# A change to a kernel

A Trainium2 kernel in raw Bass. Each change is traced through the code before it is run; then its result is given, and at the end why.

## The inputs

From the reference program:

~~~python
kernel_name = 'mk_adaln_ffn_d1_seqx_r4_637a3e'
_drawn_inputs = setup_inputs
def setup_inputs(seed: int=0):
    np.random.seed(seed)
    _w = jnp.asarray
    def _rec_inputs():
        import jax
        import jax.numpy as jnp
        _rk = jax.random.key(seed)
        x = -0.000125 + 0.9999 * jax.random.normal(jax.random.fold_in(_rk, 1), (32, 64, 256), jnp.float32)
        _lenS = 64 - jax.random.randint(jax.random.fold_in(_rk, 7), (32,), 0, max(1, 64 // 4) + 1, jnp.int32)
        _lenS2 = 64 - jax.random.randint(jax.random.fold_in(_rk, 8), (32,), 0, max(1, 64 // 4) + 1, jnp.int32)
        cond_1024 = jax.random.uniform(jax.random.fold_in(_rk, 11), (32, 256), jnp.float32, 0.0, 0.999927)
        return (x, cond_1024)
    x, cond_1024 = _rec_inputs()
    def _L0_cond_setup():
        import jax, jax.numpy as jnp
        import numpy as np
        DT = 0.001
        key = jax.random.key(seed)
        k1, k2 = jax.random.split(key)
        inputs = jax.random.normal(k1, (16, 512, 256), dtype=jnp.float32)
        initial_state = jax.random.uniform(k2, (16, 256), dtype=jnp.float32)
        return {'inputs': inputs, 'initial_state': initial_state}
    _L0_cond_all = _L0_cond_setup()
    _L0_cond_in = {k: v for k, v in _L0_cond_all.items() if k in ()}
    del _L0_cond_all
    def _L0_ffn_setup():
        import jax, jax.numpy as jnp
        import numpy as np
        HID, FFN, E, K = (256, 1024, 8, 2)
        CAP_FACTOR = 1.25
        key = jax.random.key(seed)
        k1, k2, k3, k4 = jax.random.split(key, 4)
        B, T = (4, 512)
        x = jax.random.normal(k1, (B, T, HID), dtype=jnp.float32)
        router_w = jax.random.normal(k2, (E, HID), dtype=jnp.float32) * 0.02
        w1 = jax.random.normal(k3, (E, HID, FFN), dtype=jnp.float32) * 0.02
        w2 = jax.random.normal(k4, (E, FFN, HID), dtype=jnp.float32) * 0.02
        return {'x': x, 'router_w': router_w, 'w1': w1, 'w2': w2}
    _L0_ffn_all = _L0_ffn_setup()
    _L0_ffn_in = {k: v for k, v in _L0_ffn_all.items() if k in ('router_w', 'w1', 'w2')}
    del _L0_ffn_all
    return {'x': x, 'cond_1024': cond_1024, 'L0_ffn_router_w': _L0_ffn_in['router_w'], 'L0_ffn_w1': _L0_ffn_in['w1'], 'L0_ffn_w2': _L0_ffn_in['w2']}
def setup_inputs(seed=0):
    import zlib
    import numpy as np
    out = dict(_drawn_inputs(seed))
    spreads = {}
    factors = {}
    for name, (base, spread) in spreads.items():
        noise = np.random.default_rng([zlib.crc32(name.encode()), seed]).standard_normal(out[name].shape)
        drawn = base * np.exp(spread * noise) if base else spread * noise
        out[name] = jnp.asarray(drawn.astype(out[name].dtype))
    for name, factor in factors.items():
        out[name] = (out[name] * factor).astype(out[name].dtype)
    return out
~~~

## The kernel

This version passes the check below. Parts that the changes do not touch are left out, as marked.

~~~python
from contextlib import ExitStack
import concourse.bass as bass
import numpy as np
from concourse import mybir
F32 = mybir.dt.float32
F32R = mybir.dt.float32r
BF16 = mybir.dt.bfloat16
I32 = mybir.dt.int32
U32 = mybir.dt.uint32
ALU = mybir.AluOpType
ACT = mybir.ActivationFunctionType
AX_X = mybir.AxisListType.X
P = 128
DT = np.float32(0.001)
SPIKE = float(np.float32(1.0) / DT)
TOP_K = 2
CAP_FACTOR = 1.25
HALF_ULP = 2.0 ** -25
RUN_MAX = 0.49
FAR = 4096.0
def adaln_ffn_kernel(nc, x, cond, router_w, w1, w2, out):
    B, T, H = x.shape
    E, _, FFN = w1.shape
    N = B * T
    TILES = N // P
    BPT = P // T
    KC = H // P
    FC = FFN // P
    CAP = max(1, int(CAP_FACTOR * N / E * TOP_K))
    ST = 2
    SLOTS = ST * P
    PAIRS = P
    EVENTS = P
    JM = 8
    D = E // 2
    INFO = PAIRS + JM + 2
    X_MAX = RUN_MAX / (T * float(DT)) - 0.05
    PARTS = ((0, 10), (10, TILES))
    WARM_START = 8
    WARM = (3, 3, 1)
    POOL_TILES = 1
    XG = TILES // 2
    GW = 2 * H
# ... lines 44 to 47 left out
    with ExitStack() as ctx:
        def sb(name, shape, dt=F32):
            return ctx.enter_context(nc.sbuf_tensor(name, shape, dt))
        def psum(name, shape, dt=F32):
            return ctx.enter_context(nc.psum_tensor(name, shape, dt))
        def sem(name):
            return ctx.enter_context(nc.semaphore(name))
# ... lines 55 to 84 left out
        RING = 4
        rate = sb("rate", [P, RING, 2, H])
        theta_tok = sb("theta_tok", [P, TILES, H])
        XW = H + 4
# ... lines 89 to 93 left out
        before = sb("before", [P, TILES + 1])
# ... lines 95 to 98 left out
        slot_info = sb("slot_info", [P, ST, 3])
        chan = sb("chan", [P, ST, JM])
        chan_hit = sb("chan_hit", [P, ST, JM])
        hits = sb("hits", [P, ST])
# ... lines 103 to 116 left out
        places = sb("places", [P, ST, 2 * E])
# ... lines 118 to 126 left out
        PI = 4
# ... lines 128 to 140 left out
        WR = 4
# ... lines 142 to 159 left out
        NV = 1 + 1 + ST + 1 + 2 * ST * E
# ... lines 161 to 186 left out
        GQ = 4
        NQ = TILES // GQ
        V = 28
# ... lines 190 to 203 left out
        small_in = sem("small_in")
        x_in = [sem(f"x_in{i}") for i in range(XG)]
        w2_in = [sem(f"w2_in{i}") for i in range(E)]
        copied = sem("copied")
        vec = sem("vec")
        theta_set = sem("theta_set")
        thetas = sem("thetas")
# ... lines 211 to 285 left out
        CUM = [bank[i] for i in range(3)]
        DIF = [bank[3 + i] for i in range(3)]
        TH = [bank[6 + i] for i in range(2)]
# ... lines 289 to 291 left out
        info_ps = bank[6][:, 32:32 + ST * 3].rearrange("p (t i) -> p t i", t=ST)
        keyed_ps = [bank[2 + t][:, 0:H] for t in range(ST)]
        logit_s = bank[4][:, 0:ST * E].rearrange("p (t e) -> p t e", t=ST)
        rank_ps_s = bank[5][:, 0:ST * 2 * E].rearrange("p (t e) -> p t e", t=ST)
# ... lines 296 to 298 left out
        MAP = [bank[i][:, 0:INFO] for i in (0, 1, 6, 7)]
        OUT = [bank[t][:, 0:H] for t in range(ST)]
        HID = [[bank[2], bank[3]], [bank[4], bank[5]]]
        Y = [bank[6][:, 0:H], bank[7][:, 0:H]]
        CH = FC // 2
# ... lines 304 to 311 left out
        def _(sp):
            sp.dma_start(cond3[:, :], cond.unsqueeze(0).to_broadcast([3, B, H])).then_inc(small_in, 16)
            for g in range(XG):
                sp.dma_start(x_sb[:, 2 * g:2 * g + 2, :], x_tiles[:, 2 * g:2 * g + 2, :]).then_inc(x_in[g], 16)
            for e in range(E):
# ... lines 317 to 319 left out
                if e == 1:
                    for g in range(XG):
                        sp.wait_ge(x_in[g], 16)
                    sp.dma_start(out_tiles, x_sb[:, :, :]).then_inc(copied, 16)
# ... lines 324 to 367 left out
            def numbers(out, pattern, base=0, step=0):
                return g.iota(out, pattern, base=base, channel_multiplier=step,
                              allow_small_or_imprecise_dtypes=True)
# ... lines 371 to 375 left out
            g.memset(x_bound[:, :], -X_MAX).then_inc(masks, 1)
            g.memset(before[:, 0:1], 0.0).then_inc(masks, 1)
            numbers(place[:, :], [[1, EVENTS]]).then_inc(masks, 1)
            numbers(eight[:, :], [[1, JM]]).then_inc(masks, 1)
            numbers(part[:, :], [[0, 1]], step=1).then_inc(masks, 1)
            numbers(slot_no[:, :], [[P, ST]], step=1).then_inc(masks, 1)
            numbers(desc[:, :], [[-1, E]], E).then_inc(masks, 1)
            g.memset(first_two[:, :], 0.0).then_inc(consts, 1)
            g.memset(faults[:, 1:2], 0.0).then_inc(masks, 1)
            for e in range(E):
                g.memset(slot_map[:, :, e, INFO - 1:INFO], float(e % 2 * H) - FAR).then_inc(masks, 1)
            pool.wait_ge(consts, 10)
            g.memset(first_two[:, 0:1], 1.0).then_inc(masks, 1)
            g.memset(first_two[:, E + 1:E + 2], 1.0).then_inc(masks, 1)
            pool.wait_ge(slot1_set, 1)
            for k in range(KC):
                g.affine_select(out=key_diag[:, k, :], in_=slot1[:, k * P:(k + 1) * P], compare_op=ALU.is_equal,
                                fill=0.0, base=0, pattern=[[-1, P]], channel_multiplier=1).then_inc(masks, 1)
            for d in range(D):
                g.memset(w1_got[:, d, :], 0.0).then_inc(cleared, 1)
            pool.wait_ge(cleared, D)
            pool.wait_ge(slots_set, 2)
            for j in range(TILES - POOL_TILES, TILES):
                g.tensor_scalar(to_slot[:, j, :], slot1[:, :], slot_of[:, j:j + 1], None, ALU.is_equal).then_inc(slotted2, 1)
            def split_w2(e):
                pool.wait_ge(w2_hi_set, e + 1)
                if e >= 2:
                    pool.wait_ge(y_ready, e - 1)
                g.tensor_tensor(w2_lo[:, e % 2, :, :], w2_sb[:, e % WR, :, :], w2_hi[:, e % 3, :, :],
                                ALU.subtract).then_inc(w2_lo_set[e], 1)
            def map_pairs(e):
                for t in range(ST):
                    ins = g.tensor_scalar(slot_map[:, t, e, 0:PAIRS], slot1[:, 0:PAIRS], pair_at[:, t, e:e + 1],
                                          None, ALU.is_equal)
                ins.then_inc(pairs_mapped, 1)
            def gather(d):
                pool.wait_ge(indexed, d + 1)
                g.indirect_dma_start(
                    out=w1_got[:, d, :], out_offset=None, in_=w1_rows[:, :],
                    in_offset=bass.IndirectOffsetOnAxis(ap=w1_index[:, d:d + 1], axis=0),
                    bounds_check=E * H - 1, oob_is_err=False, compute_op=ALU.bypass).then_inc(w1_in[d], 16)
            split_w2(0)
            pool.wait_ge(pair_at_set, 1)
            for e in range(1, 4):
                map_pairs(e)
            gather(0)
            map_pairs(4)
            map_pairs(5)
            gather(1)
            map_pairs(6)
            map_pairs(7)
            gather(2)
            gather(3)
            split_w2(3)
            split_w2(5)
            pool.wait_ge(copied, 16)
            for t in range(ST):
                pool.wait_ge(out_set, t + 1)
                g.indirect_dma_start(
                    out=out_rows[:, :], out_offset=bass.IndirectOffsetOnAxis(ap=out_index[:, t:t + 1], axis=0),
                    in_=ffn_out[:, t, :], in_offset=None, bounds_check=N - 1, oob_is_err=False,
                    compute_op=ALU.add).then_inc(added, 16)
            pool.wait_ge(added, 16 * ST)
        MASKS = 30
        @block.tensor
        def _(pe):
            def keep_warm(n):
                for _ in range(n):
                    nc.tensor.matmul(bank[2][:, 0:4 * P], ones_b[:, :],
                                     ones_b[:, :].unsqueeze(1).to_broadcast([P, 4, P]), start=True, stop=True)
            def spread_theta(g):
                if g >= 2:
                    pe.wait_ge(theta_out, g - 1)
                for i in range(2):
                    j = 2 * g + i
                    mm = nc.tensor.matmul(TH[g % 2][:, i * H:(i + 1) * H],
                                          spread[:, BPT * j:BPT * (j + 1), :].rearrange("k b t -> k (b t)"),
                                          theta3[:, :], start=True, stop=True)
                mm.then_inc(thetas, 1)
            def cumulate(g):
                pe.wait_ge(rates, g + 1)
                if g >= 3:
                    pe.wait_ge(floored, g - 2)
                nc.tensor.matmul(CUM[g % 3][:, 0:GW], cum_seq[:, :],
                                 rate[:, g % RING, :, :].rearrange("p j c -> p (j c)"),
                                 start=True, stop=True).then_inc(cums, 1)
            def difference(g):
                pe.wait_ge(floored, g + 1)
                if g == 2:
                    pe.wait_ge(router_out, 1)
                if g >= 3:
                    pe.wait_ge(counted, 2 * (g - 2))
                nc.tensor.matmul(DIF[g % 3][:, 0:GW], step_seq[:, :],
                                 floors[:, g % RING, :, :].rearrange("p j c -> p (j c)"),
                                 start=True, stop=True).then_inc(diffs, 1)
            def count_active(part):
                lo, hi = PARTS[part]
                pe.wait_ge(act_set, part + 1)
                pe.wait_ge(masks, MASKS)
                if part == 0:
                    pe.wait_ge(theta_out, XG)
                nc.tensor.matmul(within_ps[:, lo:hi], cum_tile[:, :], active[:, lo:hi], start=True, stop=True)
                nc.tensor.matmul(total_ps_s[:, lo:hi], ones_b[:, :], active[:, lo:hi], start=True, stop=True).then_inc(prefixed, 1)
            pe.wait_ge(ones_set, 1)
            keep_warm(WARM_START)
            pe.wait_ge(few_in, 16)
            pe.wait_ge(masks, 6)
            for k in range(KC):
                mm = nc.tensor.transpose(bank[5][:, k * E:(k + 1) * E], router_rows[:, k * P:(k + 1) * P], ident[0:E, 0:E])
            mm.then_inc(router_t, 1)
            keep_warm(4)
            pe.wait_ge(theta_set, 1)
            spread_theta(0)
            spread_theta(1)
            for g in range(XG):
                cumulate(g)
                if g + 2 < XG:
                    spread_theta(g + 2)
                if g:
                    difference(g - 1)
            count_active(0)
            difference(XG - 1)
            def compact_tile(j):
                if j < TILES - POOL_TILES:
                    pe.wait_ge(slotted, j + 1)
                else:
                    pe.wait_ge(slotted2, j + 1 - (TILES - POOL_TILES))
                for k in range(KC):
                    mm = nc.tensor.matmul(slotsT_ps[k], spikes[:, j, k * P:(k + 1) * P], to_slot[:, j, :],
                                          start=(j == 0), stop=(j == TILES - 1))
                return mm
            for j in range(4):
                compact_tile(j)
            count_active(1)
            for j in range(4, TILES):
                mm = compact_tile(j)
            mm.then_inc(compactT, 1)
            pe.wait_ge(router3_set, 1)
            pe.wait_ge(info_set, len(PARTS))
            def take_info(t):
                for j in range(TILES):
                    mm = nc.tensor.matmul(info_ps[:, t, :], to_slot[:, j, t * P:(t + 1) * P], spikes[:, j, H:H + 3],
                                          start=(j == 0), stop=(j == TILES - 1))
                mm.then_inc(informed, 1)
            take_info(0)
            pe.wait_ge(spikesT_out, 1)
            pe.wait_ge(spikesT_out2, 1)
            for t in range(ST):
                for i, k in ((i, k) for i in range(3) for k in range(KC)):
                    mm = nc.tensor.matmul(logit_s[:, t, :], spikesT[:, k, t * P:(t + 1) * P], router3[:, i, k, :],
                                          start=(i == 0 and k == 0), stop=(i == 2 and k == KC - 1))
            mm.then_inc(logits, 1)
            take_info(1)
            for t in range(ST):
                for k in range(KC):
                    mm = nc.tensor.matmul(keyed_ps[t][:, k * P:(k + 1) * P], spikesT[:, k, t * P:(t + 1) * P],
                                          key_diag[:, k, :], start=True, stop=True)
            mm.then_inc(keyed_mm, 1)
            def count_slots(dst, src):
                for t in range(ST):
                    mm = nc.tensor.matmul(dst[:, t, :], cum_tile[:, :], src[:, t, :], start=True, stop=(t == 0))
                    for before_t in range(t):
                        mm = nc.tensor.matmul(dst[:, t, :], ones_b[:, :], src[:, before_t, :],
                                              start=False, stop=(before_t == t - 1))
                return mm
            pe.wait_ge(chose, TOP_K)
            count_slots(rank_ps_s, chosen).then_inc(ranked, 1)
            nc.tensor.matmul(place_ps[:, 0, :], ones_b[:, :], zeros_b[:, :], start=True, stop=False)
            pe.wait_ge(routes, 1)
            for t in range(ST):
                if t:
                    nc.tensor.matmul(place_ps[:, t, :], ones_b[:, :], routed[:, 0, :], start=True, stop=False)
                for u in range(ST):
                    nc.tensor.matmul(place_ps[:, t, 1::2], ones_b[:, :], routed[:, u, 0::2],
                                     start=False, stop=False, skip_group_check=True)
                mm = nc.tensor.matmul(place_ps[:, t, :], cum_tile[:, :], routed[:, t, :], start=False, stop=True)
            mm.then_inc(placed, 1)
            def make_map(d):
                n = 0
                for e in (2 * d, 2 * d + 1):
                    pe.wait_ge(maps_set, e + 1)
                    if e:
                        pe.wait_ge(pairs_mapped, e)
                    for edge in (from_start, from_end):
                        for t in range(ST):
                            mm = nc.tensor.matmul(MAP[d], edge[:, t, e, :], slot_map[:, t, e, :],
                                                  start=(n == 0), stop=(n == 4 * ST - 1))
                            n += 1
                mm.then_inc(mapped, 1)
            def take_pairs():
                pe.wait_ge(info_set2, 1)
                for e in range(E):
                    for t in range(ST):
                        mm = nc.tensor.matmul(pair_ps[:, e, :], slot_map[:, t, e, 0:PAIRS], pair_info[:, t, :, e],
                                              start=(t == 0), stop=(t == ST - 1))
                mm.then_inc(pair_mm, 1)
            def hidden(d):
                pe.wait_ge(w1_in[d], 16)
                pe.wait_ge(map_out, d + 1)
                for half in range(2):
                    if d >= 2:
                        pe.wait_ge(h_done, 4 * (d - 2) + 2 + half + 1)
                    for i in range(CH):
                        f = half * CH + i
                        mm = nc.tensor.matmul(HID[d % 2][half][:, i * PAIRS:(i + 1) * PAIRS],
                                              w1_got[:, d, f * P:(f + 1) * P], ev_pair[:, d, :], start=True, stop=True)
                    mm.then_inc(h_ready, 1)
            def project(e):
                d = e // 2
                if e >= 2:
                    pe.wait_ge(y_set, e - 1)
                    if e % 2:
                        pe.wait_ge(y_hi_set, d)
                else:
                    pe.wait_ge(map_out, 3 + e)
                pe.wait_ge(w2_hi_set, e + 1)
                for f in range(FC):
                    if f % CH == 0:
                        pe.wait_ge(h_done, 4 * d + f // CH + 1)
                    nc.tensor.matmul(Y[e % 2], hT_hi[:, d % 2, f, :], w2_hi[:, e % 3, f, :],
                                     start=(f == 0), stop=False)
                pe.wait_ge(w2_lo_set[e], 1)
                for f in range(FC):
                    nc.tensor.matmul(Y[e % 2], hT_hi[:, d % 2, f, :], w2_lo[:, e % 2, f, :],
                                     start=False, stop=False)
                for f in range(FC):
                    if f % CH == 0:
                        pe.wait_ge(h_lo_set, 2 * d + f // CH + 1)
                    mm = nc.tensor.matmul(Y[e % 2], hT_lo[:, d % 2, f, :], w2_hi[:, e % 3, f, :],
                                          start=False, stop=(f == FC - 1))
                mm.then_inc(y_ready, 1)
            def combine(d):
                pe.wait_ge(paired, d + 1)
                if d == D - 1:
                    pe.wait_ge(y_set, 2 * d + 2)
                    for t in range(ST):
# ... lines 612 to 682 left out
        def _(act):
            act.dma_start(router_rows[:, :], router_w).then_inc(few_in, 16)
            def take_theta(g):
                act.wait_ge(thetas, g + 1)
                nc.scalar.copy(theta_tok[:, 2 * g:2 * g + 2, :].rearrange("p j c -> p (j c)"), TH[g % 2][:, 0:GW]).then_inc(theta_out, 1)
            def take_spikes(g):
                act.wait_ge(diffs, g + 1)
                for i in range(2):
                    j = 2 * g + i
                    nc.scalar.activation(spikes[:, j, 0:H], DIF[g % 3][:, i * H:(i + 1) * H], ACT.Copy,
                                         accum_out=count[:, j:j + 1]).then_inc(counted, 1)
            for g in range(XG):
                take_theta(g)
                if g >= 3:
                    take_spikes(g - 3)
            for g in range(XG - 3, XG):
                take_spikes(g)
            act.wait_ge(warm_set, 1)
            nc.scalar.activation(warm[:, 1:2], warm[:, 0:1], ACT.Exp).then_inc(warmed, 1)
            def round_w2(e):
                act.wait_ge(w2_in[e], 16)
                if e >= 3:
                    act.wait_ge(y_ready, e - 2)
                nc.scalar.copy(w2_hi[:, e % 3, :, :], w2_sb[:, e % WR, :, :]).then_inc(w2_hi_set, 1)
            def take_map(d):
                act.wait_ge(info_out, d + 1)
                nc.scalar.copy(ev_pair[:, d, :], MAP[d][:, 0:PAIRS]).then_inc(map_out, 1)
            def gelu(d):
                if d >= 2:
                    act.wait_ge(y_ready, 2 * (d - 1))
                for dst in (hT_hi, hT):
                    for half in range(2):
                        act.wait_ge(h_ready, 2 * d + half + 1)
                        nc.scalar.activation(dst[:, d % 2, half * CH:(half + 1) * CH, :].rearrange("p f n -> p (f n)"),
                                             HID[d % 2][half][:, 0:CH * PAIRS], ACT.Gelu, scale=SPIKE).then_inc(h_done, 1)
# ... lines 718 to 721 left out
            act.wait_ge(shift_set, 1)
            nc.scalar.activation(expo[:, :, :], shifted[:, :, :], ACT.Exp).then_inc(exps, 1)
            act.wait_ge(warmed, 1)
            nc.scalar.activation(warm[:, 2:3], warm[:, 0:1], ACT.Gelu).then_inc(warmed, 1)
            round_w2(2)
            act.wait_ge(informed, ST)
            act.wait_ge(masks, MASKS)
            nc.scalar.activation(to_slot[:, :, :].rearrange("p j s -> p (j s)"), x_sb[:, :, :].rearrange("p j c -> p (j c)"),
                                 ACT.Relu, bias=x_bound[:, 0:1], accum_out=faults[:, 0:1]).then_inc(x_seen, 1)
            for d in range(D - 1):
                take_map(d)
            gelu(0)
            round_w2(3)
            take_map(D - 1)
            gelu(1)
            round_w2(4)
            round_w2(5)
            gelu(2)
            round_w2(6)
            round_w2(7)
            gelu(3)
            for t in range(ST):
                act.wait_ge(combined, ST * (D - 1) + t + 1)
                nc.scalar.copy(ffn_out[:, t, :], OUT[t]).then_inc(out_set, 1)
            act.wait_ge(added, 16 * ST)
            act.wait_ge(verdict_set, 1)
            with act.If(act.value_load(verdict[0:1, 0:1]) != P * NV):
                act.sem_inc(h_act, 1)
                with act.Fori(0, TILES) as j:
                    act.wait_ge(g_max, j + 1)
                    nc.scalar.activation(g_e[:, :], logit, ACT.Exp, bias=g_one[:, 1:2]).then_inc(g_exps, 1)
                with act.Fori(0, E * NQ) as step:
                    for f in range(FC):
                        act.wait_ge(h_mm, step * FC + f + 1)
                        if f == 0:
                            act.wait_ge(y_mm, step + 1)
                        nc.scalar.activation(g_h[:, f, :], bank[f % 2][:, 0:GQ * P], ACT.Gelu).then_inc(h_act, 1)
        @block.vector
        def _(dve):
            v = nc.vector
            steps = [0]
            def link(ins):
                steps[0] += 1
                ins.then_inc(vec, 1)
                dve.wait_ge(vec, steps[0])
            def loose(ins):
                steps[0] += 1
                ins.then_inc(vec, 1)
            v.memset(warm[:, 0:1], 0.0).then_inc(warm_set, 1)
            loose(v.memset(carry_f[:, :], 1.0))
            dve.wait_ge(masks, 3)
            loose(v.tensor_copy(spread[:, :, :], ident3[:, :].unsqueeze(2).to_broadcast([3 * B, B, T])))
            dve.wait_ge(small_in, 16)
            link(v.tensor_scalar(theta[:, :], cond3[:, :], -1.0, 1.0, ALU.mult, ALU.add))
            link(v.tensor_scalar(theta[:, :], theta[:, :], -HALF_ULP, None, ALU.add))
            link(v.tensor_copy(theta_hi[:, :], theta[:, :]))
            link(v.tensor_tensor(theta_r[:, :], theta[:, :], theta_hi[:, :], ALU.subtract))
            link(v.tensor_copy(theta_mid[:, :], theta_r[:, :]))
            loose(v.tensor_copy(theta3[0:B, :], theta_hi[0:B, :]))
            loose(v.tensor_copy(theta3[B:2 * B, :], theta_mid[B:2 * B, :]))
            v.tensor_tensor(theta3[2 * B:, :], theta_r[2 * B:, :], theta_mid[2 * B:, :], ALU.subtract).then_inc(theta_set, 1)
            def take_rates(g):
                dve.wait_ge(x_in[g], 16)
                v.tensor_scalar(rate[:, g % RING, :, :], x_sb[:, 2 * g:2 * g + 2, :], 0.0, float(DT),
                                ALU.max, ALU.mult).then_inc(rates, 1)
            def mark_active(part):
                lo, hi = PARTS[part]
                dve.wait_ge(counted, hi)
                v.tensor_scalar(active[:, lo:hi], count[:, lo:hi], 0.5, None, ALU.is_gt).then_inc(act_set, 1)
                v.tensor_copy(spikes[:, lo:hi, H + 2], count[:, lo:hi]).then_inc(info_set, 1)
            def take_slots(part, maps=()):
                lo, hi = PARTS[part]
                dve.wait_ge(act_set, part + 1)
                dve.wait_ge(masks, MASKS)
                dve.wait_ge(prefixed, part + 1)
                loose(v.tensor_tensor_scan(before[:, lo + 1:hi + 1], carry[:, lo:hi], total_ps_s[:, lo:hi],
                                           before[:, lo:lo + 1] if part else 0.0, ALU.mult, ALU.add))
                for j in maps[0:1]:
                    map_slots(j)
                dve.wait_ge(vec, steps[0])
                loose(v.tensor_tensor(rank_t[:, lo:hi], within_ps[:, lo:hi], before[:, lo:hi], ALU.add))
                for j in maps[1:2]:
                    map_slots(j)
                dve.wait_ge(vec, steps[0])
                v.tensor_tensor(slot_of[:, lo:hi], rank_t[:, lo:hi], active[:, lo:hi], ALU.mult).then_inc(slots_set, 1)
                for j in maps[2:3]:
                    map_slots(j)
                dve.wait_ge(slots_set, part + 1)
            def map_slots(j):
                v.tensor_scalar(to_slot[:, j, :], slot1[:, :], slot_of[:, j:j + 1], None, ALU.is_equal).then_inc(slotted, 1)
            take_rates(0)
            take_rates(1)
            dve.wait_ge(router_t, 1)
            v.tensor_copy(routerT[:, :, :], bank[5][:, 0:KC * E].rearrange("p (k e) -> p k e", k=KC)).then_inc(router_out, 1)
            for g in range(XG):
                dve.wait_ge(cums, g + 1)
                dve.wait_ge(theta_out, g + 1)
                if g >= RING:
                    dve.wait_ge(diffs, g - RING + 1)
                v.tensor_tensor(floors[:, g % RING, :, :].rearrange("p j c -> p (j c)"), CUM[g % 3][:, 0:GW],
                                theta_tok[:, 2 * g:2 * g + 2, :].rearrange("p j c -> p (j c)"), ALU.is_ge).then_inc(floored, 1)
                if g + 2 < XG:
                    take_rates(g + 2)
                dve.wait_ge(vec, steps[0])
                if g == 0:
                    dve.wait_ge(router_out, 1)
                    loose(v.tensor_scalar(router_s[:, :, :], routerT[:, :, :], SPIKE, None, ALU.mult))
                if g == 1:
                    loose(v.tensor_copy(router3[:, 0, :, :], router_s[:, :, :]))
                if g == 2:
                    loose(v.tensor_tensor(router_r[:, :, :], router_s[:, :, :], router3[:, 0, :, :], ALU.subtract))
                if g == 3:
                    loose(v.tensor_copy(router3[:, 1, :, :], router_r[:, :, :]))
                if g == 4:
                    v.tensor_tensor(router3[:, 2, :, :], router_r[:, :, :], router3[:, 1, :, :], ALU.subtract).then_inc(router3_set, 1)
                if g == XG - 2:
                    mark_active(0)
            take_slots(0)
            for j in range(4):
                map_slots(j)
            mark_active(1)
            for j in range(4, 7):
                map_slots(j)
            take_slots(1, maps=(7, 8, 9))
            for j in range(10, TILES - POOL_TILES):
                map_slots(j)
            loose(v.tensor_scalar(unused[:, :], slot_no[:, :], before[:, TILES:TILES + 1], FAR, ALU.is_ge, ALU.mult))
            dve.wait_ge(compactT, 1)
            v.tensor_copy(spikesT[:, 1, :], slotsT_ps[1]).then_inc(spikesT_out2, 1)
            dve.wait_ge(logits, 1)
            link(v.tensor_reduce(top_l[:, :], logit_s, AX_X, ALU.max))
            v.tensor_tensor(shifted[:, :, :], logit_s, top_l[:, :].unsqueeze(2).to_broadcast([P, ST, E]),
                            ALU.subtract).then_inc(shift_set, 1)
            dve.wait_ge(informed, ST)
            loose(v.tensor_copy(slot_info[:, :, :], info_ps))
            dve.wait_ge(exps, 1)
            for t in range(ST):
                loose(v.max(best[:, t, :], expo[:, t, :]))
            dve.wait_ge(vec, steps[0] - ST)
            loose(v.scalar_tensor_tensor(token_no[:, :], slot_info[:, :, 1], float(P), slot_info[:, :, 0], ALU.mult, ALU.add))
            dve.wait_ge(vec, steps[0] - 1)
            for t in range(ST):
                loose(v.max_index(best_at[:, t, :], best[:, t, :], expo[:, t, :]))
            dve.wait_ge(vec, steps[0] - ST)
            loose(v.tensor_tensor(inactive[:, :], token_no[:, :], slot_no[:, :], ALU.subtract))
            dve.wait_ge(vec, steps[0] - 1)
            for k in range(TOP_K):
                v.tensor_tensor(chosen[:, :, k * E:(k + 1) * E], eight[:, :].unsqueeze(1).to_broadcast([P, ST, E]),
                                best_at[:, :, k].unsqueeze(2).to_broadcast([P, ST, E]), ALU.is_equal).then_inc(chose, 1)
            dve.wait_ge(vec, steps[0])
            for t in range(ST):
                loose(v.tensor_scalar(base[:, t, :], first_two[:, :], inactive[:, t:t + 1], unused[:, t:t + 1], ALU.mult, ALU.add))
            dve.wait_ge(chose, TOP_K)
            dve.wait_ge(ranked, 1)
            dve.wait_ge(vec, steps[0])
            link(v.tensor_tensor(rank_s[:, :, :], rank_ps_s, base[:, :, :], ALU.add))
            link(v.scalar_tensor_tensor(kept[:, :, :], rank_s[:, :, :], float(CAP), chosen[:, :, :], ALU.is_le, ALU.mult))
            link(v.tensor_tensor(routed[:, :, 0:E], kept[:, :, 0:E], kept[:, :, E:2 * E], ALU.add))
            v.tensor_tensor(routed[:, :, E:2 * E], routed[:, :, 0:E],
                            slot_info[:, :, 2].unsqueeze(2).to_broadcast([P, ST, E]), ALU.mult).then_inc(routes, 1)
            dve.wait_ge(keyed_mm, 1)
            loose(v.max(chan[:, 0, :], keyed_ps[0]))
            dve.wait_ge(routes, 1)
            dve.wait_ge(placed, 1)
            v.tensor_tensor(pair_at[:, :, :], place_ps[:, :, 0:E], routed[:, :, 0:E], ALU.mult).then_inc(pair_at_set, 1)
            loose(v.tensor_tensor(ev_start[:, :, :], place_ps[:, :, E:2 * E], routed[:, :, E:2 * E], ALU.subtract))
            loose(v.tensor_copy(places[:, :, :], place_ps))
            loose(v.max(chan[:, 1, :], keyed_ps[1]))
            dve.wait_ge(vec, steps[0])
            for t in range(ST):
                loose(v.tensor_copy(slot_map[:, t, :, PAIRS:PAIRS + JM], chan[:, t, :].unsqueeze(1).to_broadcast([P, E, JM])))
            loose(v.tensor_copy(slot_map[:, :, :, PAIRS + JM], ev_start[:, :, :]))
            def make_maps(e):
                for t in range(ST):
                    v.tensor_scalar(from_start[:, t, e, :], place[:, :], ev_start[:, t, e:e + 1], None, ALU.is_ge)
                    ins = v.tensor_scalar(from_end[:, t, e, :], place[:, :], places[:, t, E + e:E + e + 1], -1.0, ALU.is_ge, ALU.mult)
                    if e == 0:
                        ins = v.tensor_scalar(slot_map[:, t, e, 0:PAIRS], slot1[:, 0:PAIRS], pair_at[:, t, e:e + 1], None, ALU.is_equal)
                ins.then_inc(maps_set, 1)
            def make_indices(d):
                one = lambda tile: tile[:, d:d + 1]
                dve.wait_ge(mapped, d + 1)
                link(v.tensor_scalar(one(nth), MAP[d][:, PAIRS + JM:PAIRS + JM + 1], -1.0, part[:, 0:1], ALU.mult, ALU.add))
                loose(v.tensor_scalar(one(ev_base), MAP[d][:, INFO - 1:INFO], 2 * d * H - 1 + FAR, None, ALU.add))
                v.scalar_tensor_tensor(nth_chan[:, d, :], eight[:, :], one(nth), MAP[d][:, PAIRS:PAIRS + JM],
                                       ALU.is_equal, ALU.mult, accum_out=one(ev_chan)).then_inc(info_out, 1)
                dve.wait_ge(info_out, d + 1)
                dve.wait_ge(vec, steps[0])
                v.tensor_scalar(one(w1_index), one(ev_chan), one(ev_base), 0.0, ALU.add, ALU.max).then_inc(indexed, 1)
            def split_w2(e):
                dve.wait_ge(w2_hi_set, e + 1)
                if e >= 2:
                    dve.wait_ge(y_ready, e - 1)
                v.tensor_tensor(w2_lo[:, e % 2, :, :], w2_sb[:, e % WR, :, :], w2_hi[:, e % 3, :, :],
                                ALU.subtract).then_inc(w2_lo_set[e], 1)
            def split_h(d):
                for half in range(2):
                    dve.wait_ge(h_done, 4 * d + 2 + half + 1)
                    at = (slice(None), d % 2, slice(half * CH, (half + 1) * CH), slice(None))
                    v.tensor_tensor(hT_lo[at], hT[at], hT_hi[at], ALU.subtract).then_inc(h_lo_set, 1)
            def take_y(e):
                d = e // 2
                dve.wait_ge(y_ready, e + 1)
                if e % 2 == 0:
                    v.tensor_scalar(y_even[:, d % 2, :], Y[0], pair_gate[:, e:e + 1], None, ALU.mult).then_inc(y_set, 1)
                else:
                    dve.wait_ge(y_set, e)
                    v.scalar_tensor_tensor(y[:, d % 2, :], Y[1], pair_gate[:, e:e + 1], y_even[:, d % 2, :],
                                           ALU.mult, ALU.add).then_inc(y_set, 1)
            def split_y(d):
                if d >= 2:
                    dve.wait_ge(combined, ST * (d - 1))
                v.scalar_tensor_tensor(y_hi[:, d % 2, :], Y[1], pair_gate[:, 2 * d + 1:2 * d + 2], y_even[:, d % 2, :],
                                       ALU.mult, ALU.add).then_inc(y_hi_set, 1)
                dve.wait_ge(y_hi_set, d + 1)
                dve.wait_ge(y_set, 2 * d + 2)
                v.tensor_tensor(y_lo[:, d % 2, :], y[:, d % 2, :], y_hi[:, d % 2, :], ALU.subtract).then_inc(y_lo_set, 1)
            make_maps(0)
            make_maps(1)
            make_maps(2)
            loose(v.tensor_tensor(out_index[:, :], token_no[:, :], unused[:, :], ALU.add))
            loose(v.tensor_tensor(top_sum[:, :], best[:, :, 0], best[:, :, 1], ALU.add))
            make_indices(0)
            loose(v.reciprocal(top_inv[:, :], top_sum[:, :]))
            make_maps(3)
            make_maps(4)
            dve.wait_ge(vec, steps[0])
            loose(v.tensor_tensor(gate1[:, :], best[:, :, 0], top_inv[:, :], ALU.mult))
            loose(v.tensor_tensor(gate2[:, :], best[:, :, 1], top_inv[:, :], ALU.mult))
            make_indices(1)
            make_maps(5)
            make_maps(6)
            for k, (dst, gate) in enumerate(((gates_a, gate1), (gates_b, gate2))):
                loose(v.tensor_tensor(dst[:, :, :], kept[:, :, k * E:(k + 1) * E],
                                      gate[:, :].unsqueeze(2).to_broadcast([P, ST, E]), ALU.mult))
            make_indices(2)
            make_maps(7)
            dve.wait_ge(vec, steps[0])
            link(v.tensor_tensor(gates[:, :, :], gates_a[:, :, :], gates_b[:, :, :], ALU.add))
            link(v.tensor_copy(pair_info[:, :, 0, :], gates[:, :, :]))
            link(v.tensor_tensor(gates_r[:, :, :], gates[:, :, :], pair_info[:, :, 0, :], ALU.subtract))
            link(v.tensor_copy(pair_info[:, :, 1, :], gates_r[:, :, :]))
            loose(v.tensor_scalar(pair_info[:, :, 3, :], slot_no[:, :].unsqueeze(2).to_broadcast([P, ST, E]), 1.0, None, ALU.add))
            v.tensor_tensor(pair_info[:, :, 2, :], gates_r[:, :, :], pair_info[:, :, 1, :], ALU.subtract).then_inc(info_set2, 1)
            split_h(0)
            split_w2(1)
            make_indices(3)
            dve.wait_ge(pair_mm, 1)
            link(v.tensor_copy(pairs[:, :, :], pair_ps))
            loose(v.tensor_tensor(pair_slot[:, :], pairs[:, 0::2, 3], pairs[:, 1::2, 3], ALU.add))
            link(v.tensor_tensor(pair_a[:, :], pairs[:, :, 0], pairs[:, :, 1], ALU.add))
            link(v.tensor_tensor(pair_gate[:, :], pair_a[:, :], pairs[:, :, 2], ALU.add))
            take_y(0)
            def map_out_slots(d):
                v.tensor_scalar(to_out[:, d, :], slot1[:, :], pair_slot[:, d:d + 1], None, ALU.is_equal).then_inc(paired, 1)
            map_out_slots(0)
            split_w2(2)
            split_h(1)
            take_y(1)
            split_y(0)
            for d in range(1, D):
                map_out_slots(d)
            take_y(2)
            split_w2(4)
            split_h(2)
            C = 1
            link(v.tensor_scalar(in_range[:, :], cond3[:, :], 0.0, None, ALU.is_ge))
            link(v.scalar_tensor_tensor(theta_r[:, :], cond3[:, :], 1.0, in_range[:, :], ALU.is_lt, ALU.mult))
            link(v.tensor_reduce(theta[:, 0:1], theta_r[:, :], AX_X, ALU.add))
            loose(v.tensor_scalar(faults[0:3 * B, C:C + 1], theta[:, 0:1], -1.0, float(H), ALU.mult, ALU.add))
            C += 1
            loose(v.tensor_scalar(faults[:, C:C + 1], before[:, TILES:TILES + 1], -float(SLOTS), None, ALU.add))
            C += 1
            take_y(3)
            split_y(1)
            take_y(4)
            split_w2(6)
            split_h(3)
            take_y(5)
            split_y(2)
            split_w2(7)
            link(v.tensor_scalar(chan_hit[:, :, :], chan[:, :, :], 0.0, None, ALU.is_gt))
            link(v.tensor_reduce(hits[:, :], chan_hit[:, :, :], AX_X, ALU.add))
            loose(v.tensor_tensor(faults[:, C:C + ST], hits[:, :], slot_info[:, :, 2], ALU.not_equal))
            C += ST
            for ends, room in ((0, PAIRS), (E, EVENTS)):
                loose(v.tensor_scalar(faults[:, C:C + ST * E].rearrange("p (t e) -> p t e", t=ST),
# ... lines 1009 to 1011 left out
            dve.wait_ge(x_seen, 1)
            dve.wait_ge(vec, steps[0])
            take_y(6)
            link(v.tensor_scalar(fine[:, :], faults[:, :], 0.0, None, ALU.is_le))
# ... lines 1016 to 1022 left out
            with dve.If(dve.value_load(verdict[0:1, 0:1]) != P * NV):
# ... lines 1024 to 1027 left out
                def set_up(ins):
                    setup[0] += 1
                    ins.then_inc(turned_out, 1)
                    dve.wait_ge(turned_out, setup[0])
# ... lines 1032 to 1037 left out
                with dve.Fori(0, TILES) as j:
                    done = [0]
                    def link(ins):
                        done[0] += 1
                        ins.then_inc(g_vec, 1)
                        dve.wait_ge(g_vec, j * V + done[0])
                    one = lambda n: g_one[:, n:n + 1]
                    dve.wait_ge(gx_in, j * 16 + 16)
                    v.tensor_scalar(g_rate[:, :], g_x[:, :], 0.0, float(DT), ALU.max, ALU.mult).then_inc(g_rates, 1)
                    dve.wait_ge(g_cums, j + 1)
                    for k in range(KC):
# ... lines 1049 to 1064 left out
                    dve.wait_ge(g_logits, j + 1)
                    link(v.tensor_reduce(one(0), logit, AX_X, ALU.max))
                    v.tensor_scalar(one(1), one(0), -1.0, None, ALU.mult).then_inc(g_max, 1)
                    dve.wait_ge(g_exps, j + 1)
                    link(v.tensor_reduce(one(2), g_e[:, :], AX_X, ALU.max))
                    link(v.scalar_tensor_tensor(g_key[:, :], g_e[:, :], one(2), desc[:, :], ALU.is_equal, ALU.mult))
                    link(v.tensor_reduce(one(3), g_key[:, :], AX_X, ALU.max))
                    link(v.tensor_scalar(g_oh[:, 0:E], desc[:, :], one(3), None, ALU.is_equal))
                    link(v.scalar_tensor_tensor(g_e2[:, :], g_oh[:, 0:E], -2.0, g_e[:, :], ALU.mult, ALU.add))
                    link(v.tensor_reduce(one(4), g_e2[:, :], AX_X, ALU.max))
                    link(v.scalar_tensor_tensor(g_key[:, :], g_e2[:, :], one(4), desc[:, :], ALU.is_equal, ALU.mult))
                    link(v.tensor_reduce(one(5), g_key[:, :], AX_X, ALU.max))
                    v.tensor_scalar(g_oh[:, E:2 * E], desc[:, :], one(5), None, ALU.is_equal).then_inc(g_hot, 1)
                    link(v.tensor_tensor(one(6), one(2), one(4), ALU.add))
# ... lines 1079 to 1101 left out
_INS = ["x", "cond_1024", "L0_ffn_router_w", "L0_ffn_w1", "L0_ffn_w2"]
_OUTS = [((32, 64, 256), "float32")]
def kernel(**inputs):
# ... lines 1105 to 1110 left out
    for name in _INS:
        a = _np.ascontiguousarray(inputs[name])
        arrays[f"in_{name}_dram"] = a
        args.append(nc.dram_tensor(f"in_{name}_dram", a.shape, _mybir.dt.from_np(a.dtype), kind="ExternalInput").ap())
    for i, (shape, dtype) in enumerate(_OUTS):
        dt = _mybir.dt.from_np(_np.dtype(dtype))
        args.append(nc.dram_tensor(f"out_{i}_dram", shape, dt, kind="ExternalOutput").ap())
# ... lines 1118 to 1121 left out
~~~

## The check

Each version is built for the chip and then run in the instruction-level simulator with its race detector on. The run must end, and the outputs must be finite and agree with the reference within bounds. A version can fail by a data race, a semaphore race, a deadlock, NaN or inf, wrong values, a read of memory that it has not written, or a refusal by the build. The simulator fills memory that was never written with NaN and refuses most reads of bytes that still belong to an earlier tile.

## Change 1, to the kernel above

~~~diff
--- before.py
+++ after.py
@@ -488,12 +488,13 @@
             spread_theta(0)
             spread_theta(1)
             for g in range(XG):
+                if g == XG - 1:
+                    count_active(0)
                 cumulate(g)
                 if g + 2 < XG:
                     spread_theta(g + 2)
                 if g:
                     difference(g - 1)
-            count_active(0)
             difference(XG - 1)
             def compact_tile(j):
                 if j < TILES - POOL_TILES:
@@ -834,9 +835,10 @@
                     loose(v.tensor_copy(router3[:, 1, :, :], router_r[:, :, :]))
                 if g == 4:
                     v.tensor_tensor(router3[:, 2, :, :], router_r[:, :, :], router3[:, 1, :, :], ALU.subtract).then_inc(router3_set, 1)
+                if g == XG - 3:
+                    mark_active(0)
                 if g == XG - 2:
-                    mark_active(0)
-            take_slots(0)
+                    take_slots(0)
             for j in range(4):
                 map_slots(j)
             mark_active(1)
@@ -880,16 +882,17 @@
             v.tensor_tensor(routed[:, :, E:2 * E], routed[:, :, 0:E],
                             slot_info[:, :, 2].unsqueeze(2).to_broadcast([P, ST, E]), ALU.mult).then_inc(routes, 1)
             dve.wait_ge(keyed_mm, 1)
-            loose(v.max(chan[:, 0, :], keyed_ps[0]))
+            for t in range(ST):
+                loose(v.max(chan[:, t, :], keyed_ps[t]))
             dve.wait_ge(routes, 1)
             dve.wait_ge(placed, 1)
             v.tensor_tensor(pair_at[:, :, :], place_ps[:, :, 0:E], routed[:, :, 0:E], ALU.mult).then_inc(pair_at_set, 1)
             loose(v.tensor_tensor(ev_start[:, :, :], place_ps[:, :, E:2 * E], routed[:, :, E:2 * E], ALU.subtract))
             loose(v.tensor_copy(places[:, :, :], place_ps))
-            loose(v.max(chan[:, 1, :], keyed_ps[1]))
-            dve.wait_ge(vec, steps[0])
+            dve.wait_ge(vec, steps[0] - 2)
             for t in range(ST):
                 loose(v.tensor_copy(slot_map[:, t, :, PAIRS:PAIRS + JM], chan[:, t, :].unsqueeze(1).to_broadcast([P, E, JM])))
+            dve.wait_ge(vec, steps[0] - ST)
             loose(v.tensor_copy(slot_map[:, :, :, PAIRS + JM], ev_start[:, :, :]))
             def make_maps(e):
                 for t in range(ST):
~~~

### Trace

**1. The diff, hunk by hunk.**
- Tensor queue: `count_active(0)` moves from after the `g` loop to the head of trip `g == XG - 1`. It touches `within_ps`, `total_ps_s`, `active`, `act_set`, `masks`, `theta_out`, `prefixed`.
- Vector queue: `mark_active(0)` moves from trip XG-2 to trip XG-3. `take_slots(0)` moves from after the loop into trip XG-2. Among others, they touch `count`, `active`, `spikes[..., H+2]`, `before`, `rank_t`, `slot_of`, `counted`, `vec`, `slots_set`.
- Vector queue, later: both `v.max(chan...)` now precede the waits on `routes` and `placed`. One full `vec` wait becomes `steps[0] - 2`, and a wait for `steps[0] - ST` is added before the `ev_start` copy.

**2. Constants.** N = 32·64 = 2048, TILES = 16, XG = 8, `PARTS` = (0,10),(10,16). So `mark_active(0)` sits at g = 5, `take_slots(0)` at g = 6, and `count_active(0)` at the head of trip 7.

**3. Can `mark_active(0)` at g = 5 ever be released?** It waits `counted` ≥ 10. `take_spikes` gives two per group, so group 4 supplies 10, and it needs `diffs` ≥ 5. `difference(4)` is issued in the tensor queue's trip 5, after `cumulate(5)` and `spread_theta(7)`.
- `cumulate(5)` needs `rates` ≥ 6, given by `take_rates(5)` at vector trip 3, and `floored` ≥ 3.
- `spread_theta(7)` needs `theta_out` ≥ 6, given by `take_theta(5)`.
- `difference(4)` needs `floored` ≥ 5, given at vector trip 4, and `counted` ≥ 4.

On the scalar queue `take_spikes(4)` follows `take_theta(7)`, which needs `thetas` ≥ 8 from that same `spread_theta(7)`. Nothing here depends on vector work after trip 5. For early trips, 0 to 4, no line changed. The wait is met.

**4. Can `take_slots(0)` at g = 6 be released?** It needs `prefixed` ≥ 1 from `count_active(0)`. Before that the tensor queue runs trip 6: `cumulate(6)` needs `rates` ≥ 7 (vector trip 4) and `floored` ≥ 4; `difference(5)` needs `floored` ≥ 6 (vector trip 5, issued before the `mark_active(0)` wait) and `counted` ≥ 6. Then `count_active(0)` needs `act_set` ≥ 1, `theta_out` ≥ 8 (`take_theta(7)`, already ahead of `take_spikes(4)`) and `masks` ≥ 30. The vector queue at g = 6 waits first for `cums` ≥ 7, from `cumulate(6)`. All come earlier than trip 7.

The `masks` increments come from the pool queue before its `split_w2(0)`. `slot1_set` and some `consts` setters are left out; no printed vector or scalar line increments them, and no printed pool wait ahead of the last `masks` increment names a loop semaphore. No cycle shows.

**5. The last trip.** The vector queue at g = 7 waits `cums` ≥ 8; `cumulate(7)` now follows `count_active(0)`, which needs nothing from vector trip 7. `difference(6)` needs `floored` ≥ 7, already given before `take_slots(0)`. `difference(7)` needs `floored` ≥ 8 and `counted` ≥ 10. `mark_active(1)` needs `counted` = 16, hence `diffs` ≥ 8, which `difference(7)` supplies before `compact_tile(0)`. The loop drains.

**6. Which bank holds `within_ps` and `total_ps_s`, and is it free earlier?** Their definitions are left out. The guard `if part == 0: pe.wait_ge(theta_out, XG)` points to the TH banks, 6 and 7, and `info_ps` starts at column 32 of bank 6, which leaves exactly 2·16 columns. With all eight `take_theta` copies finished, neither TH bank has a reader. Between the matmuls and the vector reads in `take_slots(0)`, the tensor queue writes CUM[1] = bank 1, DIF[0] = bank 3 and DIF[1] = bank 4: no overlap with 6 or 7. The next write to the counts, `count_active(1)`, waits `act_set` ≥ 2, raised after the vector queue's own wait on `slots_set` ≥ 1. The Trainium skill's PSUM page warns that any two engines in one bank and quadrant collide even at disjoint columns; these waits separate them.

**7. Does an earlier `compact_tile` follow?** It waits `slotted`, and `map_slots(0)` still comes after the loop. `difference(7)` with `floored` ≥ 8 precedes `compact_tile(0)` on the tensor queue, so all CUM reads are finished. `spikes` of tiles 0 to 3 were completed under `counted` ≥ 10.

**8. Data of the moved reads.** `mark_active(0)` reads `count[:, 0:10]` while the scalar engine writes columns 10 and up. The write to `spikes[:, 0:10, H+2]` misses `spikes[:, j, 0:H]`. In `take_slots(0)`, the carry operand's definition is left out. Its scan and its add are each followed by a full `vec` wait, and `steps` is advanced at the new position, so later counts agree. `take_slots` is defined above the loop.

**9. The `chan` reorder: counts.** Let S be `steps[0]` after `max0`, `max1`, `ev_start`, `places`. The wait for S-2 covers both maxima, which the two broadcast copies read. Those make S+2; the new wait for S+2-2 = S covers `ev_start` and `places`. So the copy of `ev_start`, `from_start` and `from_end` in `make_maps(0)` have their sources complete. `pair_at` has no `vec` step of its own, but it stands before `ev_start` on the strict FIFO queue, and its completion lies behind step S. For t = 0 and t = 1 the destinations in `slot_map` are disjoint from the later column PAIRS+JM.

**10. Is `keyed_ps[1]` ready, and is bank 3 quiet?** `keyed_mm` is raised by the last of all keyed matmuls, in order on the tensor queue, so bank 3 is written. What changes is overlap: the read of bank 3 now runs before the wait on `placed`, while `place_ps` matmuls may run. `place_ps` is defined in a left-out line. It cannot share bank 2 (`max0` already overlaps it) or bank 5 (`rank_ps_s` is read after the zero matmul). Bank 3 is not excluded by printed lines, but nothing printed places it there; banks 0, 1, 4, 6 and 7 are otherwise candidates. HID's later use of banks 2 and 3 comes after `map_out`, well behind these reads. This stays an open risk, not a finding.

**11. Weighing.** No wait cycle, missing wait or unwritten read turned up. The riskiest new access is the early `v.max` of `keyed_ps[1]` beside the `place_ps` matmuls; its data is closed by `dve.wait_ge(keyed_mm, 1)`, while its bank neighbour rests on an unseen line. The moved counts are closed by `pe.wait_ge(theta_out, XG)`. The forecast is a pass, with a PSUM bank conflict as the chief alternative.

Verdict before the run: it passes the check (chance of passing: 80 in 100).

### Result

The version passed the check.

## Why change 1 passed

A near version failed with a data race:

~~~text
RaceCondition: Single-core race (core 0)
READ(places) without proper synchronization with prior op WRITE(places) which is DVE instruction #82, but this READ is only synchronized with DVE instructions through #81.
Prior Instruction I-1461 : DVE TensorCopy out=[dt.float32@places_set:[[32, 128], [1, 32]]] in=[dt.float32@bank4_set+64:[[512, 128], [1, 32]]]  update:S[vec]++1
[cut]
~~~

From that version to this one:

~~~diff
--- before.py
+++ after.py
@@ -893,5 +893,5 @@
             for t in range(ST):
                 loose(v.tensor_copy(slot_map[:, t, :, PAIRS:PAIRS + JM], chan[:, t, :].unsqueeze(1).to_broadcast([P, E, JM])))
-            dve.wait_ge(vec, steps[0] - ST - 1)
+            dve.wait_ge(vec, steps[0] - ST)
             loose(v.tensor_copy(slot_map[:, :, :, PAIRS + JM], ev_start[:, :, :]))
             def make_maps(e):
~~~

The riskiest place is the split `vec` wait. Let S be `steps[0]` after `loose(v.tensor_copy(places[:, :, :], place_ps))`. The two maxima are then S-3 and S-2, `ev_start` S-1 and `places` S. `dve.wait_ge(vec, steps[0] - 2)` covers both maxima for the `chan` copies. Those copies raise the count to S+2, so `dve.wait_ge(vec, steps[0] - ST)` with ST = 2 waits for S. This covers the `ev_start` copy and the `from_start` and `from_end` reads in `make_maps(0)`.

The near version waited `steps[0] - ST - 1`, that is S-1. Its message says a read of `places` is synchronized only through DVE #81, while the writer is #82, a TensorCopy out of bank 4 into `places`. The reader is not named; likely it is `from_end`, the first printed reader of `places`. Before the change the full `dve.wait_ge(vec, steps[0])` protected that read.

The rule, from the Trainium skill's VectorE page and the message, is that queue order alone does not make a read-after-write on the vector engine safe; here the read of `places` needs a wait or an explicit drain. That page also measures one intervening DVE op as enough on trn2, so the checker is stricter here; the near version on a chip is not run.

The moved counting holds because `difference(4)` and `difference(5)` need no vector work beyond trips 4 and 5.

The trace in hindsight. The forecast was right. Step 9 decided it, by counting that `steps[0] - ST` equals S and so covers `places`, the very write the near version left uncovered. One detail of step 6 is false: it puts the write of DIF[1] between the count matmuls and the reads in `take_slots(0)`, but `difference(7)` waits for `floored` ≥ 8, which the vector queue raises only in trip 7, after `take_slots(0)`. The write comes later than stated, so the conclusion of no overlap stands. Step 10 rested on the left-out `place_ps`; the message puts the source of `places` in bank 4, one of its candidates and not bank 3, so the early read of `keyed_ps[1]` shares no bank with those matmuls. Step 6 inferred the TH banks for `within_ps` and `total_ps_s`, step 8 passed over the carry operand, and step 4 passed over the setters of `slot1_set` and `consts`; the pass shows no simulator conflict there but does not print those lines.

To carry over. When a full wait on a running step counter is replaced by relative waits, number each counted step and check that the last producer, here `places`, is covered before its first reader.
